# A change to a kernel

A Trainium2 kernel in raw Bass. Each change is traced through the code before it is run; then its result is given, and at the end why.

## The inputs

From the reference program:

~~~python
kernel_name = 'mk_seq_postln_d2_jaxref_r2_342a64'
~~~

The reference program's inputs, by name, type and shape:

~~~text
L0_attn_x: float32 [8, 1024, 512]
L0_attn_Wq: float32 [512, 128]
L0_attn_bq: float32 [128]
L0_attn_Wk: float32 [512, 128]
L0_attn_bk: float32 [128]
L0_attn_Wv: float32 [512, 128]
L0_attn_bv: float32 [128]
L0_attn_Wa: float32 [512, 1]
L0_attn_ba: float32 [1]
L0_attn_Wb: float32 [512, 1]
L0_attn_bb: float32 [1]
L0_attn_Wg: float32 [512, 128]
L0_attn_bg: float32 [128]
L0_attn_Wo: float32 [128, 512]
L0_attn_bo: float32 [512]
L0_ffn_qweights: int32 [6, 512, 512]
L0_ffn_scales: float32 [6, 512, 32]
L0_ffn_biases: float32 [6, 512]
L0_ffn_lora_a: float32 [6, 32, 512]
L0_ffn_lora_b: float32 [6, 512, 32]
L0_ffn_ln_gamma: float32 [3, 512]
L0_ffn_ln_beta: float32 [3, 512]
L1_attn_Wq: float32 [512, 512]
L1_attn_Wkv: float32 [512, 128]
L1_attn_Wk: float32 [128, 512]
L1_attn_Wv: float32 [128, 0]
L1_attn_Wo: float32 [512, 512]
L1_attn_q_g: float32 [32]
L1_attn_k_g: float32 [32]
L1_ffn_U1: float32 [512, 128]
L1_ffn_V1: float32 [128, 2048]
L1_ffn_b1: float32 [2048]
L1_ffn_U2: float32 [2048, 128]
L1_ffn_V2: float32 [128, 512]
L1_ffn_b2: float32 [512]
~~~

## The kernel

This version passes the check below. Parts that the changes do not touch are left out, as marked.

~~~python
from contextlib import ExitStack
import concourse.bass as bass
from concourse import mybir
F32 = mybir.dt.float32
F32R = mybir.dt.float32r
I32 = mybir.dt.int32
U8 = mybir.dt.uint8
ALU = mybir.AluOpType
ACT = mybir.ActivationFunctionType
P = 128
LN_EPS = 1e-5
LO_ROW = 32
def wait(eng, sem, value):
    if isinstance(value, int) and value <= 0:
        return
    eng.wait_ge(sem, value)
# ... lines 17 to 23 left out
def delta_rule_layer(nc, x, w, consts, masks, x1):
# ... lines 25 to 27 left out
    GB = 4
    GROUPS = batches // GB
    CHUNKS = steps // P
    LEVELS = P.bit_length() - 1
# ... lines 32 to 35 left out
    with nc.cleanup_on_exit(), ExitStack() as ctx:
# ... lines 37 to 45 left out
        minus_half = sb("minus_half", [P, GB])
        eps = sb("eps", [P, GB])
        ident = ident4[:, 0, :]
# ... lines 49 to 61 left out
        khat = per_group("khat", [P, GB, P])
        bv = per_group("bv", [P, GB, P])
        qkT = per_group("qkT", [P, GB, 3, P])
        qkA = per_group("qkA", [P, GB, 2, P])
        DT = per_group("DT", [P, GB, P])
        A = per_group("A", [P, GB, P])
        XZ = per_group("XZ", [P, GB, 2, P])
        S = per_group("S", [P, GB, 2, P])
        xT_hi = sb("xT_hi", [P, GB, KT, P], F32R)
        xT_lo = sb("xT_lo", [P, GB, KT, P], F32R)
        qkv = sb("qkv", [P, GB, 3 * P])
        sq = sb("sq", [P, P])
        ss = sb("ss", [P, GB])
        ss_floor = sb("ss_floor", [P, GB])
        rn = sb("rn", [P, GB])
        rnb = sb("rnb", [P, GB])
        ab = sb("ab", [P, GB, 2])
        kb = sb("kb", [P, GB, P])
# ... lines 80 to 84 left out
        MnT = sb("MnT", [P, GB, P])
        W = [sb(f"W{i}", [P, GB, P]) for i in range(LEVELS)]
# ... lines 87 to 89 left out
        PT = sb("PT", [P, GB, P])
# ... lines 91 to 94 left out
        stats = sb("stats", [P, GB, 6])
# ... lines 96 to 100 left out
        p_tr = [bank("p_tr0"), bank("p_tr1")]
        p_pj = [bank("p_pj0"), bank("p_pj1")]
        p_small = bank("p_small")
        p_wide = bank("p_wide")
        p_pair = [bank("p_pair0"), bank("p_pair1")]
        wide = p_wide[:, :].rearrange("p (s n) -> p s n", s=GB)
        small = p_small[:, :].rearrange("p (s n) -> p s n", s=GB)
        pair = [p[:, :].rearrange("p (s z n) -> p s z n", s=2, z=2) for p in p_pair]
# ... lines 109 to 118 stand in the diff
            Y_ps W_done Z_ps Z_done X_ps X_done inverse_ps inverse_done KS_ps bR_done U_ps UT_ps wU_done UT_done PT_ps PT_done
            S_ps S_done O_ps og_done ogT_ps ogT_hi_done ogT_lo_done attn_ps z_done stats_done mv_done
            veps_done rstd_done x1_done x1_out""".split()
        s_ = {n: sem(n) for n in names}
        x_in_dma = [sem(f"x_in_dma{g}") for g in range(GROUPS)]
        x_res_dma = [sem(f"x_res_dma{g}") for g in range(GROUPS)]
# ... lines 125 to 140 stand in the diff
                    if what in pieces and not recurrence:
                        pieces[what](c, g, i)
                    elif what in pieces and prior is not None:
                        pieces[what](*prior, i)
            preparation(0, 0, None)
            preparation(0, 1, (0, 0))
            with eng.Fori(1, CHUNKS) as c:
                preparation(c, 0, (c - 1, 1))
                preparation(c, 1, (c, 0))
            for what, i, recurrence in ORDER:
                if what in pieces and recurrence:
                    pieces[what](CHUNKS - 1, 1, i)
        @block.sync
        def _(sp):
# ... lines 155 to 157 left out
            sp.dma_start(mask[:, :, :], masks.rearrange("p (l n) -> p l n", l=LEVELS)).then_inc(s_["mask_in"], 16)
# ... lines 159 to 162 left out
            def store(c, g):
                wait(sp, s_["x1_done"], GB * (GROUPS * c + g + 1))
                sp.dma_start(rows(x1, c, g), z[:, :, :]).then_inc(s_["x1_out"], 16)
            with sp.Fori(0, CHUNKS - 1) as c:
                for g in range(GROUPS):
                    wait(sp, s_["xT_ps"], GB * (GROUPS * c + g + 1))
# ... lines 169 to 172 left out
            for g in range(GROUPS):
                store(CHUNKS - 1, g)
            sp.wait_ge(s_["x1_out"], 16 * GROUPS * CHUNKS)
        @block.gpsimd
        def _(pool):
            nc.gpsimd.memset(w_ab[:, :, :].bitcast(F32), 0.0).then_inc(s_["w_ab_zero"], 1)
            nc.gpsimd.memset(minus_half[:, :], -0.5).then_inc(s_["filled"], 1)
# ... lines 180 to 184 left out
            nc.gpsimd.memset(a_first[:, :, :], 0.0).then_inc(s_["filled"], 1)
            for g in range(GROUPS):
                nc.gpsimd.memset(S[g][:, :, :, :], 0.0).then_inc(s_["filled"], 1)
            pool.wait_ge(s_["consts_in"], 16)
# ... lines 189 to 209 stand in the diff
                pool.wait_ge(s_["veps_done"], done)
                nc.gpsimd.tensor_tensor(rstd[:, s:s + 1], veps[:, s:s + 1], minus_half[:, s:s + 1], ALU.pow).then_inc(s_["rstd_done"], 1)
            def residual(s):
                def piece(c, g, _):
                    if s == 0:
                        pool.wait_ge(x_res_dma[g], 16 * c + 16)
# ... lines 216 to 222 stand in the diff
                act.dma_start(w_st[:, :, j * P:(j + 1) * P], w[name].rearrange("(k p) c -> p k c", p=P)).then_inc(s_["w_in"], 16)
            for j, name in enumerate(("Wa", "Wb")):
                act.dma_start(w_st[:, :, PROJ + j:PROJ + j + 1], w[name].rearrange("(k p) c -> p k c", p=P), allow_slow_non_contiguous=True).then_inc(s_["w_in"], 16)
            act.dma_start(wo_st[:, :], w["Wo"]).then_inc(s_["w_in"], 16)
            at = 0
            for name in ("bq", "bk", "bv", "bg"):
                size = w[name].shape[0]
                act.dma_start(b_all[:, at:at + size], w[name].unsqueeze(0).to_broadcast([P, size])).then_inc(s_["b_in"], 16)
                at += size
            act.dma_start(bo_all[:, :], w["bo"].unsqueeze(0).to_broadcast([P, dim])).then_inc(s_["bo_in"], 16)
            for row, name in enumerate(("ba", "bb")):
                act.dma_start(b_ab[row:row + 1, :], w[name].unsqueeze(0)).then_inc(s_["b_in"], 16)
            act.wait_ge(s_["w_in"], 16 * 7)
            nc.scalar.activation(w_hi[:, :, :], w_st[:, :, :], ACT.Copy).then_inc(s_["w_hi_done"], 1)
            nc.scalar.activation(wo_hi[:, :], wo_st[:, :], ACT.Copy).then_inc(s_["w_hi_done"], 1)
            act.wait_ge(s_["b_in"], B_IN)
            act.wait_ge(s_["bank_written"], 2)
            def seed(c, g, s):
                n = GROUPS * c + g
                if s < 2:
                    wait(act, s_["z_done"], GB * (n - 1) - 1 + s)
                else:
                    act.wait_ge(s_["proj_done"], GB * n + s - 1)
                nc.scalar.activation(p_pj[s % 2][:, :], b_all[:, :], ACT.Copy).then_inc(s_["seeded"], 1)
            def xT(c, g, s):
# ... lines 248 to 259 stand in the diff
                act.wait_ge(s_["ab_ps"], GROUPS * c + g + 1)
                nc.scalar.activation(ab_low[:, :, :], p_ab_parts[LO_ROW:, :, :], ACT.Copy).then_inc(s_["ab_low_done"], 1)
                act.wait_ge(s_["ab_sum_done"], GROUPS * c + g + 1)
                nc.scalar.activation(ab_row[:, :, :], ab_sum[:, :, :], ACT.Sigmoid, bias=b_ab[:, :]).then_inc(s_["ab_row_done"], 1)
                nc.scalar.activation(a_rest[:, :, 1:], ab_sum[:, :, 1:], ACT.Sigmoid, bias=b_ab[:, :]).then_inc(s_["ab_row_done"], 1)
            def decay(c, g, _):
                act.wait_ge(s_["abT_ps"], GROUPS * c + g + 1)
                nc.scalar.activation(ab[:, :, :], p_ab, ACT.Copy).then_inc(s_["ab_done"], 1)
# ... lines 268 to 278 stand in the diff
            def Y(c, g, i):
                for h in range(2):
                    act.wait_ge(s_["Z_ps"], 2 * ((LEVELS - 1) * (GROUPS * c + g) + i - 1) + h + 1)
                    nc.scalar.activation(XZ[g][:, 2 * h:2 * h + 2, 1, :], pair[h][:, :, 1, :], ACT.Copy).then_inc(s_["Z_done"], 1)
            def X(c, g, i):
                for h in range(2):
                    act.wait_ge(s_["X_ps"], 2 * ((LEVELS - 2) * (GROUPS * c + g) + i - 1) + h + 1)
                    nc.scalar.activation(XZ[g][:, 2 * h:2 * h + 2, 0, :], pair[h][:, :, 0, :], ACT.Copy).then_inc(s_["X_done"], 1)
            def inverse(c, g, _):
# ... lines 288 to 294 stand in the diff
            nc.vector.tensor_tensor(w_lo[:, :, :], w_st[:, :, 0:PROJ], as_f32(w_hi[:, :, 0:PROJ]), ALU.subtract).then_inc(s_["w_lo_done"], 1)
            dve.wait_ge(s_["w_ab_zero"], 1)
            nc.vector.tensor_copy(w_ab[:, :, 0:2], w_st[:, :, PROJ:]).then_inc(s_["w_ab_done"], 1)
            nc.vector.tensor_tensor(w_ab[:, :, LO_ROW:], w_st[:, :, PROJ:], as_f32(w_hi[:, :, PROJ:]), ALU.subtract).then_inc(s_["w_ab_done"], 1)
# ... lines 299 to 301 left out
            def xT(c, g, s):
                dve.wait_ge(s_["xT_hi_done"], GB * (GROUPS * c + g) + s + 1)
                nc.vector.tensor_tensor(xT_lo[:, s, :, :], tr4[s % 2], as_f32(xT_hi[:, s, :, :]),
                                        ALU.subtract).then_inc(s_["xT_lo_done"], 1)
# ... lines 306 to 336 stand in the diff
                wait_apart(dve, s_["M_ps"], GROUPS * c + g + 1, settled)
                nc.vector.copy_predicated(W[0][:, :, :], mask[:, 0:1, :].to_broadcast([P, GB, P]), wide).then_inc(s_["W0_done"], 1)
            def Y(c, g, i):
                for h in range(2):
                    wait_apart(dve, s_["Y_ps"], 2 * ((LEVELS - 1) * (GROUPS * c + g) + i - 1) + h + 1, settled)
                    nc.vector.copy_predicated(W[i][:, 2 * h:2 * h + 2, :], mask[:, i:i + 1, :].to_broadcast([P, 2, P]),
# ... lines 343 to 349 stand in the diff
                dve.wait_ge(s_["U_ps"], GROUPS * c + g + 1)
                nc.vector.tensor_tensor(wU[:, :, :], pair4[0], DT[g][:, :, P - 1:P].to_broadcast([P, GB, P]), ALU.mult).then_inc(s_["wU_done"], 1)
            def PT_(c, g, _):
                dve.wait_ge(s_["PT_ps"], GROUPS * c + g + 1)
                nc.vector.tensor_tensor(PT[:, :, :], wide, DT[g][:, :, :], ALU.mult).then_inc(s_["PT_done"], 1)
            def O(c, g, _):
                n = GROUPS * c + g
                dve.wait_ge(s_["O_ps"], n + 1)
                nc.vector.tensor_tensor(og[:, :, :], small, gate[g][:, :, :], ALU.mult).then_inc(s_["og_done"], 1)
                for s in range(GB):
                    dve.wait_ge(s_["S_ps"], 2 * n + s // 2 + 1)
                    nc.vector.scalar_tensor_tensor(S[g][:, s, :, :], S[g][:, s, :, :], A[g][:, s, P - 1:P], pair[s // 2][:, s % 2, :, :],
                                                   ALU.mult, ALU.add).then_inc(s_["S_done"], 1)
            def ogT(c, g, _):
                dve.wait_ge(s_["ogT_hi_done"], GROUPS * c + g + 1)
                nc.vector.tensor_tensor(ogT_lo[:, :, :], small, as_f32(ogT_hi[:, :, :]), ALU.subtract).then_inc(s_["ogT_lo_done"], 1)
            def z_(c, g, s):
                n = GROUPS * c + g
                if s == 0:
                    dve.wait_ge(s_["res_done"], GB * n + GB)
# ... lines 370 to 375 stand in the diff
                nc.vector.bn_aggr(mv[:, s, :], stats[:, s, :]).then_inc(s_["mv_done"], 1)
            def norm(c, g, s):
                done = GB * (GROUPS * c + g) + s + 1
                dve.wait_ge(s_["mv_done"], done)
# ... lines 380 to 387 stand in the diff
            pe.wait_ge(s_["filled"], FILLED)
            mm = nc.tensor.matmul
            for i in range(2):
                mm(p_pj[i][:, :], ident, ident4[:, :, :].rearrange("p s n -> p (s n)"), start=True, stop=True).then_inc(s_["bank_written"], 1)
            def xT(c, g, s):
# ... lines 393 to 397 left out
                for k in range(KT):
                    last = nc.tensor.transpose(tr4[s % 2][:, k, :], x_in[g][:, s, k * P:(k + 1) * P], ident)
                last.then_inc(s_["xT_ps"], 1)
            def proj(c, g, s):
                n = GROUPS * c + g
                if isinstance(n, int) and n == s == 0:
                    pe.wait_ge(s_["w_lo_done"], 2)
                pe.wait_ge(s_["xT_lo_done"], GB * n + s + 1)
                pe.wait_ge(s_["seeded"], GB * n + s + 1)
                out, cols = p_pj[s % 2][:, :], slice(0, PROJ)
                for k in range(KT):
                    mm(out, xT_hi[:, s, k, :], w_hi[:, k, cols], start=False, stop=False, skip_group_check=True)
                    mm(out, xT_hi[:, s, k, :], w_lo[:, k, cols], start=False, stop=False, skip_group_check=True)
                    last = mm(out, xT_lo[:, s, k, :], w_hi[:, k, cols], start=False, stop=k == KT - 1, skip_group_check=True)
# ... lines 412 to 418 stand in the diff
                for k in range(KT):
                    mm(p_ab_parts, w_ab[:, k, :], xT_hi[:, :, k, :], start=k == 0, stop=False, skip_group_check=True)
                    last = mm(p_ab_row, w_ab[:, k, 0:2], xT_lo[:, :, k, :], start=False, stop=k == KT - 1, skip_group_check=True)
                last.then_inc(s_["ab_ps"], 1)
            def decay(c, g, _):
                n = GROUPS * c + g
                settled = (s_["filled"], FILLED)
                if not (isinstance(n, int) and n == 0):
                    wait_apart(pe, s_["PT_done"], n, settled)
                wait_apart(pe, s_["ab_row_done"], 2 * n + 2, settled)
                for s in range(GB):
                    last = nc.tensor.transpose(p_ab[:, s, :], ab_row[:, s, :], ident[0:2, 0:2])
# ... lines 431 to 451 stand in the diff
                pe.wait_ge(s_["MnT_done"], n + 1)
                pe.wait_ge(s_["scan_done"], 2 * n + 2)
                for s in range(GB):
                    last = nc.tensor.transpose(wide[:, s, :], MnT[:, s, :], ident)
                last.then_inc(s_["M_ps"], 1)
            def Y(c, g, i):
                n = GROUPS * c + g
                if i == 1:
                    pe.wait_ge(s_["W0_done"], n + 1)
                    wait(pe, s_["S_done"], GB * n)
                for h in range(2):
                    if i > 1:
                        pe.wait_ge(s_["X_done"], 2 * ((LEVELS - 2) * n + i - 2) + h + 1)
                    X = W[0] if i == 1 else XZ[g][:, :, 0, :]
                    for s in (2 * h, 2 * h + 1):
                        last = mm(halves[h][:, s % 2, :], MnT[:, s, :], X[:, s, :], start=True, stop=True)
                    last.then_inc(s_["Y_ps"], 1)
                    for s in (2 * h, 2 * h + 1):
                        last = nc.tensor.transpose(pair[h][:, s % 2, 1, :], X[:, s, :], ident)
                    last.then_inc(s_["Z_ps"], 1)
            def X(c, g, i):
                e = 2 * ((LEVELS - 1) * (GROUPS * c + g) + i - 1)
                for h in range(2):
                    pe.wait_ge(s_["Z_done"], e + h + 1)
                    pe.wait_ge(s_["W_done"], e + h + 1)
                    for s in (2 * h, 2 * h + 1):
                        last = mm(pair[h][:, s % 2, 0, :], XZ[g][:, s, 1, :], W[i][:, s, :], start=True, stop=True)
                    last.then_inc(s_["X_ps"], 1)
            def inverse(c, g, i):
                e = 2 * ((LEVELS - 1) * (GROUPS * c + g) + i - 1)
                for h in range(2):
                    pe.wait_ge(s_["Z_done"], e + h + 1)
                    pe.wait_ge(s_["W_done"], e + h + 1)
                    for s in (2 * h, 2 * h + 1):
                        last = mm(pair[h][:, s % 2, 0, :], W[i][:, s, :], XZ[g][:, s, 1, :], start=True, stop=True)
                    last.then_inc(s_["inverse_ps"], 1)
            def KS(c, g, _):
                n = GROUPS * c + g
                pe.wait_ge(s_["qkA_done"], n + 1)
                wait(pe, s_["S_done"], GB * (n - 1))
                for s in range(GB):
                    last = mm(wide[:, s, :], qkA[g][:, s, 1, :], S[g][:, s, 1, :], start=True, stop=True)
                last.then_inc(s_["KS_ps"], 1)
            def U(c, g, _):
# ... lines 496 to 498 left out
                for s in range(GB):
                    last = mm(pair4[1][:, s, :], bR[:, s, :], XZ[g][:, s, 1, :], start=True, stop=True)
                last.then_inc(s_["UT_ps"], 1)
                for s in range(GB):
                    last = mm(pair4[0][:, s, :], XZ[g][:, s, 1, :], bR[:, s, :], start=True, stop=True)
                last.then_inc(s_["U_ps"], 1)
            def PT_(c, g, _):
                pe.wait_ge(s_["UT_done"], GROUPS * c + g + 1)
                for s in range(GB):
                    last = mm(wide[:, s, :], UT[:, s, :], qkT[g][:, s, 0, :], start=True, stop=True)
# ... lines 509 to 516 stand in the diff
                for s in range(GB):
                    last = mm(small[:, s, :], PT[:, s, :], khat[g][:, s, :], start=False, stop=s == GB - 1, skip_group_check=True)
                last.then_inc(s_["O_ps"], 1)
            def S_(c, g, _):
                n = GROUPS * c + g
                pe.wait_ge(s_["wU_done"], n + 1)
                for s in range(GB):
                    mm(pair[s // 2][:, s % 2, 0, :], wU[:, s, :], khat[g][:, s, :], start=True, stop=True)
                    last = mm(pair[s // 2][:, s % 2, 1, :], khat[g][:, s, :], wU[:, s, :], start=True, stop=True)
                    if s % 2:
                        last.then_inc(s_["S_ps"], 1)
            def ogT(c, g, _):
                pe.wait_ge(s_["og_done"], GROUPS * c + g + 1)
                for s in range(GB):
                    last = nc.tensor.transpose(small[:, s, :], og[:, s, :], ident)
                last.then_inc(s_["ogT_ps"], 1)
            def attn(c, g, s):
                n = GROUPS * c + g
# ... lines 535 to 540 stand in the diff
                mm(out, ogT_lo[:, s, :], wo_hi[:, :], start=False, stop=True).then_inc(s_["attn_ps"], 1)
            run(pe, {"xT": xT, "ab": ab_, "proj": proj, "decay": decay, "qkT": qkT_, "kk": kk, "M": M, "Y": Y, "X": X, "inverse": inverse,
                     "KS": KS, "U": U, "PT": PT_, "S": S_, "O": O, "ogT": ogT, "attn": attn})
def quantised_mlp_layer(nc, x1, w, consts, x3):
    rows_total, dim = x1.shape
    KT = dim // P
    LAYERS, _, RANK = w["lora_b"].shape
    GROUPS = w["scales"].shape[2]
    BLOCKS = LAYERS // 2
    R = 512
    RT = R // P
    STREAMS = 2
# ... lines 553 to 555 left out
    with nc.cleanup_on_exit(), ExitStack() as ctx:
# ... lines 557 to 563 left out
        ident = sb("ident", [P, P])
# ... lines 565 to 576 left out
        with ExitStack() as prep:
# ... lines 578 to 585 left out
            names = """small_in la_in b_in unit_done lbT_ps lbT_done
                dequant_done lbT_now_done lora_ps w_done wT_ps W_hi_done W_lo_done""".split()
# ... lines 588 to 594 left out
            def _(sp):
                sp.dma_start(ident[:, :], consts[:, 0:P]).then_inc(s_["small_in"], 16)
                sp.dma_start(lb[:, :, :, :], w["lora_b"].rearrange("l (k p) r -> p l k r", p=P)).then_inc(s_["small_in"], 16)
                sp.dma_start(scale[:, :, :, :], w["scales"].rearrange("l (k p) g -> p l k g", p=P)).then_inc(s_["small_in"], 16)
                def layer(l):
                    for k in range(KT):
                        wait(sp, s_["dequant_done"], KT * l - KT + k + 1)
# ... lines 602 to 608 left out
            def _(act):
                act.dma_start(la[:, :, :], w["lora_a"].rearrange("l r d -> r l d")).then_inc(s_["la_in"], 16)
                for i, l in enumerate(BIAS_LAYERS):
                    act.dma_start(b_all[:, i, :], w["biases"][l:l + 1, :].to_broadcast([P, dim])).then_inc(s_["b_in"], 16)
# ... lines 613 to 616 left out
                for l in range(LAYERS):
                    act.wait_ge(s_["lbT_ps"], l + 1)
                    nc.scalar.activation(lbT[:, l, :], lora_bank[l % 2][0:RANK, :], ACT.Copy).then_inc(s_["lbT_done"], 1)
                def lora_of(l):
                    wait(act, s_["lora_ps"], KT * l)
                    nc.scalar.activation(lbT_now[:, :].unsqueeze(1), lbT[:, bass.ds(l, 1), :], ACT.Copy).then_inc(s_["lbT_now_done"], 1)
                def high_parts(l):
                    for k in range(KT):
                        act.wait_ge(s_["wT_ps"], KT * l + k + 1)
                        nc.scalar.activation(W_hi[:, bass.ds(l, 1), :, k * P:(k + 1) * P], wT_bank[k][:, :].rearrange("p (l k n) -> p l k n", l=1, k=KT),
                                             ACT.Copy).then_inc(s_["W_hi_done"], 1)
# ... lines 628 to 634 left out
            def _(dve):
                dve.wait_ge(*SMALL_IN)
                nc.vector.tensor_scalar(unit[:, :, :, :], scale[:, :, :, :], 1.0 / QUANT_STEP, None, ALU.mult).then_inc(s_["unit_done"], 1)
                dve.wait_ge(s_["unit_done"], 1)
                def dequant(l, k):
                    dve.wait_ge(q_in[k], 16 * l + 16)
                    wait(dve, s_["wT_ps"], KT * l - KT + k + 1)
                    nc.vector.scalar_tensor_tensor(
                        w_row[:, k, :].rearrange("p (g n) -> p g n", g=GROUPS), q_st[:, k, :].rearrange("p (g n) -> p g n", g=GROUPS), QUANT_STEP,
                        unit[:, bass.ds(l, 1), k, :].rearrange("p l g -> p (l g)").unsqueeze(2).to_broadcast([P, GROUPS, dim // GROUPS]),
                        ALU.subtract, ALU.mult).then_inc(s_["dequant_done"], 1)
# ... lines 646 to 667 left out
            def _(pe):
                pe.wait_ge(*SMALL_IN)
                for l in range(LAYERS):
                    wait(pe, s_["lbT_done"], l - 1)
# ... lines 672 to 676 left out
                def lora(l, k):
# ... lines 678 to 681 left out
                    nc.tensor.matmul(lora_bank[k][:, :].unsqueeze(1), lbT_now[:, k * P:(k + 1) * P], la[:, bass.ds(l, 1), :], start=True, stop=True).then_inc(s_["lora_ps"], 1)
                def transposed(l, k):
                    pe.wait_ge(s_["w_done"], KT * l + k + 1)
                    wait(pe, s_["W_lo_done"], KT * l - KT + k + 1)
# ... lines 686 to 703 left out
        stats = per_stream("stats", [P, RT, 6])
# ... lines 705 to 707 left out
        minus_half = sb("minus_half", [P, RT])
        names = """seeded x_out xT_ps h_part h_hi_done h_lo_done h_biased lin_ps stats_done mv_done var_done
            rstd_done lin_read yT_ps gelu_done g_lo_done mlp_ps h_new z_ps z_done x3_done""".split()
        S = [{n: sem(f"{n}_{m}") for n in names} for m in range(STREAMS)]
# ... lines 712 to 715 left out
        ORDER = []
# ... lines 717 to 748 left out
        def moved(order, piece, after):
            order = [p for p in order if p != piece]
# ... lines 751 to 758 left out
        def run(eng, stages, order):
            for what, m, b, i, behind in order:
                if not behind and what in stages:
                    stages[what](0, m, b, i)
            with eng.Fori(1, STEPS) as t:
                for what, m, b, i, behind in order:
                    if what in stages:
                        stages[what](t - behind, m, b, i)
            for what, m, b, i, behind in order:
                if behind and what in stages:
                    stages[what](STEPS - 1, m, b, i)
        PRODUCTS = [piece for piece in ORDER if piece[0] in ("up", "down", "leave")]
        assert len(PRODUCTS) % len(lin) == 0
        lin_of = {piece[:4]: lin[n % len(lin)] for n, piece in enumerate(PRODUCTS)}
        def lin_free(eng, t, *piece):
            n = [p[:4] for p in PRODUCTS].index(piece) - len(lin)
            what, m, b, i, behind = PRODUCTS[n]
# ... lines 776 to 779 left out
            wait(eng, S[m][signal], count)
        SEED_AHEAD = 2
        ORDER_ACT = []
        for n, piece in enumerate(ORDER):
            if piece in PRODUCTS:
                what, m, b, i, behind = PRODUCTS[(PRODUCTS.index(piece) + SEED_AHEAD) % len(PRODUCTS)]
# ... lines 786 to 795 left out
        def _(sp):
            def load(t, m):
                sp.wait_ge(S[m]["z_ps"], RT * t)
                sp.dma_start(x_in[m][:, :, :], rows(x1, t, m)).then_inc(x_in_dma[m], 16)
            def load_residual(t, m):
                sp.wait_ge(S[m]["yT_ps"], KT * BLOCKS * (t + 1))
                sp.dma_start(y[m][:, :, :], rows(x1, t, m)).then_inc(y_in_dma[m], 16)
            def store(t, m):
                sp.wait_ge(S[m]["x3_done"], RT * t + RT)
                sp.dma_start(rows(x3, t, m), y[m][:, :, :]).then_inc(S[m]["x_out"], 16)
# ... lines 806 to 815 left out
            for m in range(STREAMS):
                sp.wait_ge(S[m]["x_out"], 16 * STEPS)
        @block.gpsimd
        def _(pool):
            nc.gpsimd.memset(minus_half[:, :], -0.5).then_inc(filled, 1)
            def scale_of(t, m, b, r, factor, add):
# ... lines 822 to 825 left out
                nc.gpsimd.tensor_scalar(var[m][:, c], v, factor, add, ALU.mult, ALU.add).then_inc(s["var_done"], 1)
                pool.wait_ge(s["var_done"], n)
                nc.gpsimd.tensor_tensor(rstd[m][:, c], var[m][:, c], minus_half[:, c], ALU.pow).then_inc(s["rstd_done"], 1)
# ... lines 829 to 834 left out
        def _(act):
            def enter(t, m, b, k):
                s = S[m]
                act.wait_ge(s["xT_ps"], KT * t + k + 1)
                nc.scalar.activation(h_hi[m][:, k, :], tr[k][:, :], ACT.Copy).then_inc(s["h_hi_done"], 1)
# ... lines 840 to 845 left out
            def down(t, m, b, k):
# ... lines 847 to 851 left out
                nc.scalar.activation(h_hi[m][:, k, :], h(m, k), ACT.Copy).then_inc(s["h_hi_done"], 1)
            def seed(t, m, b, r):
                lin_free(act, t, "up", m, b, r)
                nc.scalar.activation(lin_of["up", m, b, r][:, :], b_all[:, BIAS_LAYERS.index(2 * b), :], ACT.Copy).then_inc(S[m]["seeded"], 1)
# ... lines 856 to 862 left out
        def _(dve):
            dve.wait_ge(filled, 1)
            def split_h(t, m, at, k, src):
                s = S[m]
                dve.wait_ge(s["h_hi_done"], KT * (BLOCKS * t + at) + k + 1)
                nc.vector.tensor_tensor(h_lo[m][:, k, :], src, as_f32(h_hi[m][:, k, :]), ALU.subtract).then_inc(s["h_lo_done"], 1)
            def enter(t, m, b, k):
                split_h(t, m, 0, k, tr[k][:, :])
            def row_stats(t, m, b, r, src):
                s = S[m]
                n = RT * ((BLOCKS + 1) * t + b) + r
                nc.vector.bn_stats(stats[m][:, r, :], src).then_inc(s["stats_done"], 1)
                wait_apart(dve, s["stats_done"], n + 1, (filled, 1))
                nc.vector.bn_aggr(mv[m][:, r, :], stats[m][:, r, :]).then_inc(s["mv_done"], 1)
            def up(t, m, b, r):
# ... lines 878 to 880 left out
                if b == 0 and r == 0:
                    wait(dve, s["x_out"], 16 * t)
                for e in ([r - 1] if r else []) + ([r] if r == RT - 1 else []):
# ... lines 884 to 886 left out
                    nc.vector.tensor_scalar(y[m][:, e, :], lin_of["up", m, b, e][:, :], mv[m][:, e, 0:1], rstd[m][:, e:e + 1],
                                            ALU.subtract, ALU.mult).then_inc(s["lin_read"], 1)
# ... lines 889 to 906 left out
            def leave(t, m, b, r):
# ... lines 908 to 914 left out
                for e in ([r - 1] if r else []) + ([r] if r == RT - 1 else []):
# ... lines 916 to 918 left out
                    nc.vector.tensor_scalar(y[m][:, e, :], y[m][:, e, :], mv[m][:, e, 0:1], rstd[m][:, e:e + 1],
                                            ALU.subtract, ALU.mult).then_inc(s["x3_done"], 1)
            run(dve, {"enter": enter, "up": up, "turn": turn, "down": down, "leave": leave}, ORDER_DVE)
        @block.tensor
        def _(pe):
            mm = nc.tensor.matmul
            def enter(t, m, b, k):
# ... lines 926 to 928 left out
                if m == 0:
                    wait(pe, S[1]["g_lo_done"], KT * (BLOCKS * t - 1) + k + 1)
                else:
                    pe.wait_ge(S[0]["h_lo_done"], KT * BLOCKS * t + k + 1)
# ... lines 933 to 947 left out
            def turn(t, m, b, k):
# ... lines 949 to 951 left out
                if m == 1:
                    pe.wait_ge(S[0]["g_lo_done"], KT * (BLOCKS * t + b) + k + 1)
                elif b > 0:
                    pe.wait_ge(S[1]["g_lo_done"], KT * (BLOCKS * t + b - 1) + k + 1)
                else:
                    pe.wait_ge(S[1]["h_lo_done"], KT * BLOCKS * t + k + 1)
# ... lines 958 to 971 left out
            def down(t, m, b, j):
# ... lines 973 to 975 left out
                down_part(t, m, b, j, range(headed, KT)).then_inc(S[m]["mlp_ps"], 1)
# ... lines 977 to 987 left out
            def leave_residual(t, m, b, r):
                lin_free(pe, t, "leave", m, b, r)
                if r == 0:
                    pe.wait_ge(S[m]["h_biased"], KT * t + KT)
# ... lines 992 to 994 left out
            def leave(t, m, b, r):
# ... lines 996 to 998 left out
                leave_part(t, m, b, r, range(headed, KT)).then_inc(S[m]["z_ps"], 1)
# ... lines 1000 to 1007 left out
def low_rank_mlp_layer(nc, x3, w, consts, out):
# ... lines 1009 to 1013 left out
    RT = R // P
# ... lines 1015 to 1021 left out
    with nc.cleanup_on_exit(), ExitStack() as ctx:
# ... lines 1023 to 1034 left out
        ident = sb("ident", [P, P])
        eps = sb("eps", [P, RT])
        minus_half = sb("minus_half", [P, RT])
# ... lines 1038 to 1050 left out
        stats = sb("stats", [P, RT, 6])
# ... lines 1052 to 1061 left out
        s_ = {n: sem(n) for n in names}
# ... lines 1063 to 1081 left out
        def _(sp):
            sp.dma_start(ident[:, :], consts[:, 0:P]).then_inc(s_["ident_in"], 16)
# ... lines 1084 to 1111 left out
        def _(pool):
            nc.gpsimd.memset(eps[:, :], LN_EPS).then_inc(s_["filled"], 1)
            nc.gpsimd.memset(minus_half[:, :], -0.5).then_inc(s_["filled"], 1)
            pool.wait_ge(*FILLED)
            def scale(t, i, r):
# ... lines 1117 to 1120 left out
                nc.gpsimd.tensor_tensor(rstd[:, r:r + 1], veps[:, r:r + 1], minus_half[:, r:r + 1], ALU.pow).then_inc(s_["rstd_done"], 1)
            def residual(t, i):
                pool.wait_ge(x_res_dma[i], 16 * t + 16)
                for r in range(RT):
                    nc.gpsimd.tensor_tensor(x_res[i][:, r, :], x_res[i][:, r, :], b2_all[:, :], ALU.add).then_inc(s_["res_done"], 1)
            def leave(t, i):
                for r in range(RT):
                    scale(t, i, r)
                for r in range(RT):
                    wait_apart(pool, s_["rstd_done"], RT * (2 * t + i) + r + 1, FILLED)
                    nc.gpsimd.tensor_scalar(z[i][:, r, :], z[i][:, r, :], mv[:, r, 0:1], rstd[:, r:r + 1],
                                            ALU.subtract, ALU.mult).then_inc(s_["x_done"], 1)
# ... lines 1133 to 1141 left out
        def _(act):
            act.dma_start(b1[:, :], w["b1"].rearrange("(k p) -> p k", p=P), allow_slow_non_contiguous=True).then_inc(s_["b1_in"], 16)
            act.dma_start(b2_all[:, :], w["b2"].unsqueeze(0).to_broadcast([P, dim])).then_inc(s_["b2_in"], 16)
            def weight(n):
                act.wait_ge(w_in[n], 16)
                nc.scalar.activation(w_hi[n][:], w_st[n][:], ACT.Copy).then_inc(s_["w_hi_done"], 1)
            def enter(u, k):
                act.wait_ge(s_["xT_ps"], KT * u + k + 1)
                nc.scalar.activation(xT_hi[:, k, :], p_io[k % 2][:, :], ACT.Copy).then_inc(s_["xT_hi_done"], 1)
            def enter_p(u, i):
                act.wait_ge(s_["p_ps"], u + 1)
                nc.scalar.activation(p_hi[i][:, :], p_p[:, :], ACT.Copy).then_inc(s_["p_hi_done"], 1)
            def leave_q(u, i):
                act.wait_ge(s_["g_used"], FT * u + FT)
                nc.scalar.activation(q_hi[:, :], p_q[i][:, :], ACT.Copy).then_inc(s_["q_hi_done"], 1)
# ... lines 1157 to 1182 left out
        def _(dve):
# ... lines 1184 to 1195 left out
            def leave(t, i, r):
                u = 2 * t + i
                n = RT * u + r + 1
                if r == 0:
                    dve.wait_ge(s_["res_done"], RT * u + RT)
                    wait(dve, x_out[i], 16 * t)
# ... lines 1202 to 1204 left out
                if r == 0:
                    wait(dve, s_["x_done"], RT * u)
                nc.vector.bn_stats(stats[:, r, :], z[i][:, r, :]).then_inc(s_["stats_done"], 1)
                wait_apart(dve, s_["stats_done"], n, FILLED)
                nc.vector.bn_aggr(mv[:, r, :], stats[:, r, :]).then_inc(s_["mv_done"], 1)
# ... lines 1210 to 1236 left out
            for r in range(RT):
# ... lines 1238 to 1240 left out
                nc.vector.tensor_scalar(z[1][:, r, :], z[1][:, r, :], mv[:, r, 0:1], rstd[:, r:r + 1],
                                        ALU.subtract, ALU.mult).then_inc(s_["x_done"], 1)
        @block.tensor
        def _(pe):
            mm = nc.tensor.matmul
# ... lines 1246 to 1250 left out
            def enter(t, i, k):
# ... lines 1252 to 1256 left out
                else:
                    wait(pe, s_["z_done"], RT * (u - 1) - 1 + k)
# ... lines 1259 to 1266 left out
            def q_part(u, i, e):
                pe.wait_ge(s_["g_lo_done"], FT * u + e + 1)
                if e == 0:
                    wait(pe, s_["q_lo_done"], u - 1)
# ... lines 1271 to 1339 left out
~~~

## The check

Each version is built for the chip and then run in the instruction-level simulator with its race detector on. The run must end, and the outputs must be finite and agree with the reference within bounds. A version can fail by a data race, a semaphore race, a deadlock, NaN or inf, wrong values, a read of memory that it has not written, or a refusal by the build. The simulator fills memory that was never written with NaN and refuses most reads of bytes that still belong to an earlier tile. The race detector takes semaphore waits and drains, with what follows from them, as order. Queue order serves between TensorE's matmuls and transposes, except in the row-tile case below; on another engine it does not order a compute instruction's write after an earlier compute instruction's read, whatever the distance. It also counts as data races, when nothing orders them, two engines on one PSUM bank and 32-partition quadrant, reads included; two matmuls from different row tiles of one tiling mode into one bank and quadrant; and two Pool instructions in which different Q7 cores both read or both write the same 16 partitions, the cores being counted from each operand's start partition. A wait on an engine's compute instruction covers its earlier compute instructions. Most reads of SBUF or PSUM bytes last written under another tensor's name are refused, padding included.

## Change 1, to the kernel above

~~~diff
--- before.py
+++ after.py
@@ -109,10 +109,10 @@
         pair4 = [p[:, :].rearrange("p (s n) -> p s n", s=GB) for p in p_pair]
         tr4 = [p[:, :].rearrange("p (s n) -> p s n", s=GB) for p in p_tr]
         halves = [p[:, 0:2 * P].rearrange("p (s n) -> p s n", s=2) for p in (p_wide, p_tr[1])]
-        p_ab_row = p_small[0:2, :].rearrange("p (s n) -> p s n", s=GB)
-        p_ab_parts = p_small[0:LO_ROW + 2, :].rearrange("p (s n) -> p s n", s=GB)
-        p_ab = p_small[:, 0:2 * GB].rearrange("p (s z) -> p s z", z=2)
+        p_ab_row = p_tr[0][0:2, :].rearrange("p (s n) -> p s n", s=GB)
+        p_ab_parts = p_tr[0][0:LO_ROW + 2, :].rearrange("p (s n) -> p s n", s=GB)
         p_a0 = p_tr[1][:, 0:GB]
+        p_ab = p_tr[0][:, 0:2 * GB].rearrange("p (s z) -> p s z", z=2)
         names = """consts_in mask_in w_ident w_in b_in bo_in res_done w_hi_done w_lo_done w_ab_zero w_ab_done ab_low_done ab_sum_done bank_written seeded filled
             xT_ps xT_hi_done xT_lo_done ab_ps ab_row_done abT_ps row_zero proj_ps sq_done floor_done proj_done ab_done rn_done kbv_done
             qkT_ps qkT_done abc_ps a_first_done scan_done qkA_done kk_ps MnT_done M_ps W0_done
@@ -125,16 +125,16 @@
         block = ctx.enter_context(nc.Block())
         def rows(dram, c, g):
             return dram[g * GB:(g + 1) * GB, bass.ds(c * P, P), :].rearrange("b p d -> p b d")
-        ORDER = [
-            ("xT", 0, False), ("xT", 1, False), ("KS", 0, True), ("proj", 0, False), ("U", 0, True),
-            ("xT", 2, False), ("proj", 1, False), ("PT", 0, True), ("xT", 3, False), ("S", 0, True),
-            ("ab", 0, False), ("proj", 2, False), ("proj", 3, False), ("decay", 0, False), ("O", 0, True),
-            ("qkT", 0, False), ("ogT", 0, True), ("kk", 0, False), ("attn", 0, True), ("M", 0, False),
-            ("attn", 1, True), ("Y", 1, False), ("z", 0, True), ("X", 1, False)]
-        for i in range(2, LEVELS):
-            ORDER += [("Y", i, False)]
-            ORDER += [("attn", i, True)] * (i < GB) + [("z", i - 1, True)] * (i - 1 < GB) + [("norm", i - 2, True)] * (i - 2 < GB)
-            ORDER += [("X" if i < LEVELS - 1 else "inverse", i, False)]
+        def order(text):
+            pieces = []
+            for word in text.split():
+                what, i = word.rstrip("'").split(".")
+                pieces.append((what, int(i), word.endswith("'")))
+            return pieces
+        ORDER = order("""
+            xT.0 xT.1 KS.0' proj.0 sq.0 copy.0 U.0' xT.2 proj.1 sq.1 copy.1 PT.0' xT.3 S.0' O.0' ab.0 root.0 proj.2 sq.2 copy.2 ogT.0' decay.0 kh.0
+            proj.3 sq.3 root.1 qkT.0 copy.3 qkT.1 attn.0' A.0 kh.1 kk.0 qkT.2 qkT.3 qkA.0 attn.1' bv.0 z.0' kk.1 attn.2' z.1' MnT.0 M.0 attn.3' W0.0
+            Y.1 z.2' X.1 Y.2 z.3' stats.0' X.2 Y.3 stats.1' norm.0' X.3 Y.4 stats.2' norm.1' X.4 Y.5 stats.3' norm.2' X.5 Y.6 norm.3' inverse.6""")
         def run(eng, pieces):
             def preparation(c, g, prior):
                 for what, i, recurrence in ORDER:
@@ -189,21 +189,25 @@
             for i in range(LEVELS):
                 nc.gpsimd.tensor_copy(W[i][:, :, :], ident4[:, :, :]).then_inc(s_["w_ident"], 1)
             pool.wait_ge(s_["filled"], FILLED)
-            def decay(c, g, _):
-                n = GROUPS * c + g
-                pool.wait_ge(s_["floor_done"], n + 1)
-                nc.gpsimd.tensor_tensor(rn[:, :], ss_floor[:, :], minus_half[:, :], ALU.pow).then_inc(s_["rn_done"], 1)
-                pool.wait_ge(s_["rn_done"], 2 * n + 1)
+            def root(c, g, h):
+                n = GROUPS * c + g
+                half = slice(2 * h, 2 * h + 2)
+                pool.wait_ge(s_["floor_done"], 2 * n + h + 1)
+                nc.gpsimd.tensor_tensor(rn[:, half], ss_floor[:, half], minus_half[:, half], ALU.pow).then_inc(s_["rn_done"], 1)
+            def kh(c, g, h):
+                n = GROUPS * c + g
+                half = slice(2 * h, 2 * h + 2)
+                pool.wait_ge(s_["rn_done"], 4 * n + 2 * h + 1)
                 pool.wait_ge(s_["ab_done"], n + 1)
-                nc.gpsimd.tensor_tensor(rnb[:, :], rn[:, :], ab[:, :, 1], ALU.mult).then_inc(s_["rn_done"], 1)
-            def qkT_(c, g, _):
+                nc.gpsimd.tensor_tensor(rnb[:, half], rn[:, half], ab[:, half, 1], ALU.mult).then_inc(s_["rn_done"], 1)
+            def qkA_(c, g, _):
                 n = GROUPS * c + g
                 pool.wait_ge(s_["qkT_done"], GB * n + GB)
                 pool.wait_ge(s_["scan_done"], 2 * n + 2)
                 nc.gpsimd.tensor_tensor(
                     qkA[g][:, :, :, :], qkT[g][:, :, 0:2, :],
                     A[g][:, :, :].unsqueeze(2).to_broadcast([P, GB, 2, P]), ALU.mult).then_inc(s_["qkA_done"], 1)
-            def z_(c, g, s):
+            def stats_(c, g, s):
                 done = GB * (GROUPS * c + g) + s + 1
                 pool.wait_ge(s_["mv_done"], done)
                 nc.gpsimd.tensor_tensor(veps[:, s:s + 1], mv[:, s, 1:2], eps[:, s:s + 1], ALU.add).then_inc(s_["veps_done"], 1)
@@ -216,7 +220,7 @@
                     nc.gpsimd.tensor_tensor(x_res[g][:, s, :], x_res[g][:, s, :], bo_all[:, :], ALU.add).then_inc(s_["res_done"], 1)
                 return piece
             pool.wait_ge(s_["bo_in"], 16)
-            run(pool, {"KS": residual(0), "U": residual(1), "PT": residual(2), "S": residual(3), "decay": decay, "qkT": qkT_, "z": z_})
+            run(pool, {"KS": residual(0), "U": residual(1), "PT": residual(2), "S": residual(3), "root": root, "kh": kh, "qkA": qkA_, "stats": stats_})
         @block.scalar
         def _(act):
             for j, name in enumerate(("Wq", "Wk", "Wv", "Wg")):
@@ -248,12 +252,13 @@
                 act.wait_ge(s_["xT_ps"], GB * (GROUPS * c + g) + s + 1)
                 nc.scalar.activation(xT_hi[:, s, :, :], tr4[s % 2], ACT.Copy).then_inc(s_["xT_hi_done"], 1)
                 seed(c, g, s)
-            def proj(c, g, s):
+            def square(c, g, s):
                 n = GROUPS * c + g
                 act.wait_ge(s_["proj_ps"], GB * n + s + 1)
                 wait(act, s_["sq_done"], GB * n + s)
                 nc.scalar.activation(sq[:, :], p_pj[s % 2][:, P:2 * P], ACT.Square,
                                      accum_out=ss[:, s:s + 1]).then_inc(s_["sq_done"], 1)
+            def copy_(c, g, s):
                 nc.scalar.activation(qkv[:, s, :], p_pj[s % 2][:, 0:3 * P], ACT.Copy)
                 nc.scalar.activation(gate[g][:, s, :], p_pj[s % 2][:, 3 * P:4 * P], ACT.Sigmoid).then_inc(s_["proj_done"], 1)
             def ab_(c, g, _):
@@ -268,11 +273,10 @@
             def U(c, g, _):
                 act.wait_ge(s_["UT_ps"], GROUPS * c + g + 1)
                 nc.scalar.activation(UT[:, :, :], pair4[1], ACT.Copy).then_inc(s_["UT_done"], 1)
-            def qkT_(c, g, _):
-                for s in range(GB):
-                    act.wait_ge(s_["qkT_ps"], GB * (GROUPS * c + g) + s + 1)
-                    nc.scalar.activation(qkT[g][:, s, :, :], p_tr[s % 2][:, 0:3 * P].rearrange("p (j n) -> p j n", j=3),
-                                         ACT.Copy).then_inc(s_["qkT_done"], 1)
+            def qkT_(c, g, s):
+                act.wait_ge(s_["qkT_ps"], GB * (GROUPS * c + g) + s + 1)
+                nc.scalar.activation(qkT[g][:, s, :, :], p_tr[s % 2][:, 0:3 * P].rearrange("p (j n) -> p j n", j=3),
+                                     ACT.Copy).then_inc(s_["qkT_done"], 1)
             def ogT(c, g, _):
                 act.wait_ge(s_["ogT_ps"], GROUPS * c + g + 1)
                 nc.scalar.activation(ogT_hi[:, :, :], small, ACT.Copy).then_inc(s_["ogT_hi_done"], 1)
@@ -288,7 +292,7 @@
                 for h in range(2):
                     act.wait_ge(s_["inverse_ps"], 2 * (GROUPS * c + g) + h + 1)
                     nc.scalar.activation(XZ[g][:, 2 * h:2 * h + 2, 1, :], pair[h][:, :, 0, :], ACT.Copy).then_inc(s_["inverse_done"], 1)
-            run(act, {"xT": xT, "ab": ab_, "decay": decay, "proj": proj, "U": U, "qkT": qkT_, "ogT": ogT, "Y": Y, "X": X, "inverse": inverse})
+            run(act, {"xT": xT, "ab": ab_, "decay": decay, "sq": square, "copy": copy_, "U": U, "qkT": qkT_, "ogT": ogT, "Y": Y, "X": X, "inverse": inverse})
         @block.vector
         def _(dve):
             dve.wait_ge(s_["w_hi_done"], 2)
@@ -306,31 +310,38 @@
             def ab_(c, g, _):
                 dve.wait_ge(s_["ab_low_done"], GROUPS * c + g + 1)
                 nc.vector.tensor_tensor(ab_sum[:, :, :], p_ab_row, ab_low[:, :, :], ALU.add).then_inc(s_["ab_sum_done"], 1)
+            def root(c, g, h):
+                n = GROUPS * c + g
+                half = slice(2 * h, 2 * h + 2)
+                dve.wait_ge(s_["sq_done"], GB * n + 2 * h + 2)
+                nc.vector.tensor_scalar(ss_floor[:, half], ss[:, half], 1e-24, None, ALU.max).then_inc(s_["floor_done"], 1)
             def decay(c, g, _):
                 n = GROUPS * c + g
-                dve.wait_ge(s_["sq_done"], GB * n + GB)
-                nc.vector.tensor_scalar(ss_floor[:, :], ss[:, :], 1e-24, None, ALU.max).then_inc(s_["floor_done"], 1)
                 dve.wait_ge(s_["abc_ps"], n + 1)
                 nc.vector.tensor_copy(a_first[:, :, 0], p_a0).then_inc(s_["a_first_done"], 1)
                 nc.vector.tensor_tensor_scan(DT[g][:, :, :].rearrange("p s n -> p (s n)"), p_wide[:, :],
                                              ident4[:, :, :].rearrange("p s n -> p (s n)"), 0.0, ALU.mult, ALU.add).then_inc(s_["scan_done"], 1)
-                dve.wait_ge(s_["proj_done"], GB * n + GB)
-                dve.wait_ge(s_["rn_done"], 2 * n + 2)
-                k = qkv[:, :, P:2 * P]
-                nc.vector.tensor_tensor(kb[:, :, :], k, rnb[:, :].unsqueeze(2).to_broadcast([P, GB, P]), ALU.mult).then_inc(s_["kbv_done"], 1)
-                nc.vector.tensor_tensor(khat[g][:, :, :], k, rn[:, :].unsqueeze(2).to_broadcast([P, GB, P]), ALU.mult).then_inc(s_["kbv_done"], 1)
-            def qkT_(c, g, _):
+            def kh(c, g, h):
+                n = GROUPS * c + g
+                half = slice(2 * h, 2 * h + 2)
+                dve.wait_ge(s_["proj_done"], GB * n + 2 * h + 2)
+                dve.wait_ge(s_["rn_done"], 4 * n + 2 * h + 2)
+                k = qkv[:, half, P:2 * P]
+                nc.vector.tensor_tensor(kb[:, half, :], k, rnb[:, half].unsqueeze(2).to_broadcast([P, 2, P]), ALU.mult).then_inc(s_["kbv_done"], 1)
+                nc.vector.tensor_tensor(khat[g][:, half, :], k, rn[:, half].unsqueeze(2).to_broadcast([P, 2, P]), ALU.mult).then_inc(s_["kbv_done"], 1)
+            def A_(c, g, _):
                 n = GROUPS * c + g
                 dve.wait_ge(s_["a_first_done"], n + 1)
                 nc.vector.tensor_tensor_scan(A[g][:, :, :].rearrange("p s n -> p (s n)"), p_wide[:, :],
                                              a_first[:, :, :].rearrange("p s n -> p (s n)"), 0.0, ALU.mult, ALU.add).then_inc(s_["scan_done"], 1)
+            def bv_(c, g, _):
                 nc.vector.tensor_tensor(bv[g][:, :, :], qkv[:, :, 2 * P:3 * P], ab[:, :, 1:2].to_broadcast([P, GB, P]), ALU.mult).then_inc(s_["kbv_done"], 1)
-            def kk(c, g, _):
-                n = GROUPS * c + g
-                dve.wait_ge(s_["kk_ps"], n + 1)
+            def MnT_(c, g, _):
+                n = GROUPS * c + g
+                dve.wait_ge(s_["kk_ps"], 2 * n + 2)
                 dve.wait_ge(s_["scan_done"], 2 * n + 1)
-                nc.vector.scalar_tensor_tensor(MnT[:, :, :], tr4[0], -1.0, DT[g][:, :, :], ALU.mult, ALU.mult).then_inc(s_["MnT_done"], 1)
-            def M(c, g, _):
+                nc.vector.scalar_tensor_tensor(MnT[:, :, :], small, -1.0, DT[g][:, :, :], ALU.mult, ALU.mult).then_inc(s_["MnT_done"], 1)
+            def W0(c, g, _):
                 if isinstance(c, int) and (c, g) == (0, 0):
                     dve.wait_ge(s_["w_ident"], LEVELS)
                     dve.wait_ge(s_["mask_in"], 16)
@@ -343,7 +354,7 @@
                                               halves[h]).then_inc(s_["W_done"], 1)
             def KS(c, g, _):
                 n = GROUPS * c + g
-                dve.wait_ge(s_["kbv_done"], 3 * n + 3)
+                dve.wait_ge(s_["kbv_done"], 5 * n + 5)
                 dve.wait_ge(s_["KS_ps"], n + 1)
                 nc.vector.tensor_tensor(bR[:, :, :], bv[g][:, :, :], wide, ALU.subtract).then_inc(s_["bR_done"], 1)
             def U(c, g, _):
@@ -370,6 +381,8 @@
                     wait(dve, s_["x1_out"], 16 * n)
                 dve.wait_ge(s_["attn_ps"], GB * n + s + 1)
                 nc.vector.tensor_tensor(z[:, s, :], p_pj[s % 2][:, :], x_res[g][:, s, :], ALU.add).then_inc(s_["z_done"], 1)
+            def stats_(c, g, s):
+                n = GROUPS * c + g
                 dve.wait_ge(s_["z_done"], GB * n + s + 1)
                 nc.vector.bn_stats(stats[:, s, :], z[:, s, :]).then_inc(s_["stats_done"], 1)
                 wait_apart(dve, s_["stats_done"], GB * n + s + 1, settled)
@@ -380,8 +393,8 @@
                 dve.wait_ge(s_["rstd_done"], done)
                 nc.vector.tensor_scalar(z[:, s, :], z[:, s, :], mv[:, s, 0:1], rstd[:, s:s + 1],
                                         ALU.subtract, ALU.mult).then_inc(s_["x1_done"], 1)
-            run(dve, {"xT": xT, "ab": ab_, "decay": decay, "qkT": qkT_, "kk": kk, "M": M, "Y": Y, "KS": KS, "U": U, "PT": PT_, "O": O,
-                      "ogT": ogT, "z": z_, "norm": norm})
+            run(dve, {"xT": xT, "ab": ab_, "root": root, "decay": decay, "kh": kh, "A": A_, "bv": bv_, "MnT": MnT_, "W0": W0, "Y": Y, "KS": KS, "U": U, "PT": PT_, "O": O,
+                      "ogT": ogT, "z": z_, "stats": stats_, "norm": norm})
         @block.tensor
         def _(pe):
             pe.wait_ge(s_["consts_in"], 16)
@@ -412,7 +425,6 @@
                 last.then_inc(s_["proj_ps"], 1)
             def ab_(c, g, _):
                 n = GROUPS * c + g
-                wait(pe, s_["ogT_lo_done"], n - 1)
                 pe.wait_ge(s_["xT_lo_done"], GB * n + GB)
                 if isinstance(n, int) and n == 0:
                     pe.wait_ge(s_["w_ab_done"], 2)
@@ -431,21 +443,24 @@
                 last.then_inc(s_["abT_ps"], 1)
                 mm(p_wide[:, :], row_a[:, :], a_rest[:, :, :].rearrange("p s n -> p (s n)"), start=True, stop=True)
                 mm(p_a0, row_a[:, :], ab_row[:, :, 0], start=True, stop=True).then_inc(s_["abc_ps"], 1)
-            def qkT_(c, g, _):
-                n = GROUPS * c + g
-                pe.wait_ge(s_["kbv_done"], 3 * n + 2)
-                pe.wait_ge(s_["a_first_done"], n + 1)
-                for s in range(GB):
-                    if s >= 2:
-                        pe.wait_ge(s_["qkT_done"], GB * n + s - 1)
-                    for j, src in enumerate((qkv[:, s, 0:P], kb[:, s, :], khat[g][:, s, :])):
-                        last = nc.tensor.transpose(p_tr[s % 2][:, j * P:(j + 1) * P], src, ident)
-                    last.then_inc(s_["qkT_ps"], 1)
-            def kk(c, g, _):
-                n = GROUPS * c + g
-                pe.wait_ge(s_["qkT_done"], GB * n + GB)
-                for s in range(GB):
-                    last = mm(tr4[0][:, s, :], qkT[g][:, s, 2, :], qkT[g][:, s, 1, :], start=True, stop=True)
+            def qkT_(c, g, s):
+                n = GROUPS * c + g
+                if s % 2 == 0:
+                    pe.wait_ge(s_["kbv_done"], 5 * n + s + 2)
+                if s == 0:
+                    pe.wait_ge(s_["ab_sum_done"], n + 1)
+                if s == 1:
+                    pe.wait_ge(s_["a_first_done"], n + 1)
+                if s >= 2:
+                    pe.wait_ge(s_["qkT_done"], GB * n + s - 1)
+                for j, src in enumerate((qkv[:, s, 0:P], kb[:, s, :], khat[g][:, s, :])):
+                    last = nc.tensor.transpose(p_tr[s % 2][:, j * P:(j + 1) * P], src, ident)
+                last.then_inc(s_["qkT_ps"], 1)
+            def kk(c, g, h):
+                n = GROUPS * c + g
+                pe.wait_ge(s_["qkT_done"], GB * n + 2 * h + 2)
+                for s in (2 * h, 2 * h + 1):
+                    last = mm(small[:, s, :], qkT[g][:, s, 2, :], qkT[g][:, s, 1, :], start=True, stop=True)
                 last.then_inc(s_["kk_ps"], 1)
             def M(c, g, _):
                 n = GROUPS * c + g
@@ -509,8 +524,6 @@
                 last.then_inc(s_["PT_ps"], 1)
             def O(c, g, _):
                 n = GROUPS * c + g
-                if not isinstance(n, int) or n < GROUPS * CHUNKS - 1:
-                    pe.wait_ge(s_["ab_done"], n + 2)
                 for s in range(GB):
                     mm(small[:, s, :], qkA[g][:, s, 0, :], S[g][:, s, 0, :], start=s == 0, stop=False, skip_group_check=True)
                 pe.wait_ge(s_["PT_done"], n + 1)
@@ -535,6 +548,8 @@
                 pe.wait_ge(s_["ogT_lo_done"], n + 1)
                 if s >= 2:
                     pe.wait_ge(s_["z_done"], GB * n + s - 1)
+                elif not isinstance(n, int) or n < GROUPS * CHUNKS - 1:
+                    pe.wait_ge(s_["proj_done"], GB * n + GB + s + 3)
                 out = p_pj[s % 2][:, :]
                 mm(out, ogT_hi[:, s, :], wo_hi[:, :], start=True, stop=False)
                 mm(out, ogT_hi[:, s, :], wo_lo[:, :], start=False, stop=False)
~~~

### Trace

1. Hunks, in order.
 - PSUM views: `p_ab_row`, `p_ab_parts` and `p_ab` move from bank `p_small` to `p_tr[0]`.
 - `ORDER` becomes a parsed string with finer pieces; `O.0'` and `ogT.0'` now come before `decay.0`.
 - Pool: `decay` splits into `root` and `kh` halves (`floor_done` 2 per group, `rn_done` 4); `qkT` is renamed `qkA`, `z` becomes `stats`.
 - ACT: `proj` splits into `sq` and `copy`; `qkT` runs per s.
 - DVE: `root`, `decay`, `kh`, `A`, `bv`, `MnT`, `W0`, `stats`; `kbv_done` 5 per group; MnT reads `small`.
 - PE: `ab_` loses its `ogT_lo_done` wait; `qkT` per s; `kk` per half into `small`, with `kk_ps` 2 per group; `O` loses its `ab_done` wait; `attn` gains a `proj_done` wait.

2. Parsing. `"U.0'".rstrip("'").split(".")` gives U and 0, recurrence True. `LEVELS` is 7, so Y.1 to Y.6, X.1 to X.5 and inverse.6 cover the former list. Every new name appears in the `run` dictionaries of the engines that define it. `settled` in `stats_` is the name that `Y` on DVE also uses without a local definition, so it belongs to the enclosing block; that line itself is left out.

3. Queue orders per preparation.
 - PE: xT0 xT1 KS' proj0 U' xT2 proj1 PT' xT3 S' O' ab proj2 ogT' decay proj3 qkT0 qkT1 attn0' kk0 qkT2 qkT3 attn1' kk1 attn2' M attn3' Y1 X1 and so on.
 - ACT: xT0 xT1 sq0 copy0 U' xT2 sq1 copy1 xT3 ab sq2 copy2 ogT' decay sq3 qkT0 copy3 qkT1 qkT2 qkT3, then Y and X.
 - DVE: xT0 xT1 KS' U' xT2 PT' xT3 O' ab root0 ogT' decay kh0 root1 A kh1 bv z0' z1' MnT W0 Y1 z2' Y2 z3' stats0' and so on.
 - Pool: four residuals, root0 kh0 root1 kh1 qkA, stats.

4. Bank `p_tr[0]`: does `ab` overwrite xT.2 while it is read? PE waits `xT_lo_done` at 4n+4, which covers DVE's reads and, through `xT_hi_done`, ACT's. `ab` writes partitions 0 to 33. ACT reads 32 to 33, then DVE reads 0 to 1 after `ab_low_done`, then ACT increments `ab_row_done` after `ab_sum_done`. PE decay waits `ab_row_done` 2n+2 before the `p_ab` transposes, so both reads are closed.

5. Does qkT.0 overwrite `p_ab` before ACT has copied it? PE waits `kbv_done` 5n+2, met by DVE kh.0, which waited `rn_done` 4n+2, met by Pool kh.0, which waited `ab_done` n+1. Ordered. qkT.1 writes `p_tr[1]`, where `p_a0` lies; it waits `a_first_done` n+1. qkT.2 and qkT.3 wait `qkT_done` 4n+1 and 4n+2.

6. Next writes of these banks. xT.0 of n+1 needs ACT's read of qkT.2: kk.1 already waited `qkT_done` 4n+4. xT.1 follows halves[1], whose DVE reads `inverse` covers by `W_done`. xT.2 and xT.3 come after proj.0 and proj.1, which waited `xT_lo_done`. The left-out lines in xT are not needed for this. Y.1's halves[1] follows kk.1's wait as well.

7. Bank `p_small`. kk.0 follows the prior group's ogT', read by ACT and DVE. attn.0' stands before kk.0 on PE and waits `ogT_lo_done`, and DVE's subtract waited `ogT_hi_done`; both reads are closed. For n=0 there is no earlier user in the recurrence. kk.0 and kk.1 write disjoint columns, each with start and stop, and DVE reads only at `kk_ps` 2n+2, so no read meets a write in the bank. The next write, O', comes after M, which waited `MnT_done`. O' starts at s=0 only, which by the Trainium skill's PSUM page clears the bits of the whole bank on all four quadrants, so s=1 to 3 overwrite and the PT products add. No other PE write to `small` stands inside O'. The removed `ab_done` and `ogT_lo_done` waits guarded a sharing that is gone.

8. Bank `p_wide`. PT' is read by DVE; O' and decay both wait `PT_done`. Decay's product is scanned twice, for DT and A; M waits `scan_done` 2n+2 before it writes. Y.1 waits `W0_done`.

9. Banks `p_pj`. attn.0' writes bank 0 after proj.2 of the current group, read by sq.2 and copy.2. With prior n, it waits `proj_done` 4(n+1)+3, which is copy.2; attn.1' waits 4(n+1)+4, which is copy.3. In the final drain n equals GROUPS*CHUNKS-1 and the wait is skipped: PE already waited `kbv_done` 5n+4, and kh.1 waited `proj_done` 4n+4. The seeds: s=2 waits 4n+1 (copy.0), s=3 waits 4n+2 (copy.1), both earlier on ACT. For s=0 and n=1 no wait is emitted, yet ACT waited `Z_ps` after kh.1 had seen copy.3, so its own reads are closed.

10. `rn_done` counts: root.0 4n+1, kh.0 4n+2, root.1 4n+3, kh.1 4n+4. Pool kh waits 4n+2h+1 and DVE 4n+2h+2, matching. `floor_done` 2n+h+1 matches. `kbv_done`: 2, 4, 5 per group against waits 5n+2, 5n+4 and 5n+5. Each semaphore has one incrementing engine in `delta_rule_layer`.

11. Reuse of SBUF. Could Pool's root of n+1 overwrite `rn` while DVE kh of n reads it? Its `floor_done` wait is on a later DVE instruction and covers the read. `ss_floor` is rewritten after DVE saw `rn_done`. `ss` is rewritten by ACT after qkT.0 and qkT.2, whose chain passes kh. `qkv` and `ab` are read by bv on DVE; MnT follows it, then M, then `Z_ps`, which ACT waits on before the next copy.0. `kb`: DVE MnT waits `kk_ps`, covering PE's reads. `a_first`: W0 waits `M_ps`, which follows `scan_done`. `copy` has no `proj_ps` wait, but sq of the same s stands before it on ACT and holds that wait.

12. Deadlock. copy.3 stands behind ACT qkT.0. qkT.0 needs kh.0, which needs copy.1, sq.1 and decay, all earlier. attn.0' needs copy.2, earlier. kh.1 needs copy.3 and root.1, which needs sq.3, hence proj.3, before qkT.0 on PE. attn.2' needs z.0', whose DVE predecessors kh.1 and bv are reachable; kk.1 needs only ACT qkT.3. MnT needs kk.1, before attn.2'. M follows. z.2' needs Y.1 on DVE and attn.2'. O' needs PT_done and ogT' needs `og_done`, whose DVE predecessors come before ab. No cycle closes. The left-out sync loads and stores depend on xT and norm pieces that stay inside the same preparation.

13. Tail. stats.s waits `z_done`, Pool stats waits `mv_done`, norm waits `rstd_done`; z.0' waits `x1_out`, so `z`, `mv` and `stats` are reused only after norm.3'. Half slices keep shapes [P,2] and [P,2,P], and Pool touches SBUF only.

14. Weighing: no fault was found. The riskiest new access is qkT.0 writing over `p_ab` in `p_tr[0]`, closed by `pool.wait_ge(s_["ab_done"], n + 1)` in kh; next is attn.0' over `p_pj[0]`, closed by the new `proj_done` wait. Remaining doubt lies in left-out waits. The forecast is a pass.

Verdict before the run: it passes the check (chance of passing: 88 in 100).

### Result

The version passed the check. It also gave the right result on a Trainium2 chip.

## Why change 1 passed

A near version failed with a data race:

~~~text
PsumBankConflict: PSUM bank conflict (core 0): Activation READ(delta_p_tr1) and the earlier PE WRITE(delta_p_tr1) both use PSUM bank 1, partitions 0-31, and nothing orders them: the earlier instruction is PE instruction #68 and engine Activation is only synchronized with PE instructions through #66.
Prior Instruction I-1797 :  PE Matmult out=[dt.float32@delta_p_tr1_set:[[512, 128], [1, 4]]] in=[dt.float32@delta_ab_row_set:[[512, 2], [128, 4]], dt.float32@delta_row_a_set:[[128, 2], [1, 128]]] start_tensor_calc=True stop_tensor_calc=True tile_size=(32, 128) tile_position=(0, 0)  update:S[delta_abc_ps]++1
[cut]
~~~

From that version to this one:

~~~diff
--- before.py
+++ after.py
@@ -113,5 +113,5 @@
         p_ab_parts = p_tr[0][0:LO_ROW + 2, :].rearrange("p (s n) -> p s n", s=GB)
         p_a0 = p_tr[1][:, 0:GB]
-        p_ab = p_tr[1][:, 2 * GB:4 * GB].rearrange("p (s z) -> p s z", z=2)
+        p_ab = p_tr[0][:, 0:2 * GB].rearrange("p (s z) -> p s z", z=2)
         names = """consts_in mask_in w_ident w_in b_in bo_in res_done w_hi_done w_lo_done w_ab_zero w_ab_done ab_low_done ab_sum_done bank_written seeded filled
             xT_ps xT_hi_done xT_lo_done ab_ps ab_row_done abT_ps row_zero proj_ps sq_done floor_done proj_done ab_done rn_done kbv_done
~~~

The easiest place to break is `decay` on PE. Its transposes write `p_ab` and raise `abT_ps`, and without a further wait PE issues the `p_wide` product and then `mm(p_a0, row_a[:, :], ab_row[:, :, 0], ...)`. ACT waits only `abT_ps` before it reads `p_ab`, so its read can run beside the `p_a0` write.

The near version had `p_ab = p_tr[1][:, 2 * GB:4 * GB]`, in the bank of `p_a0`. The columns are disjoint, but the check counts two engines on one bank and quadrant, and the Trainium skill's PSUM page says a different address in the same bank and quadrant still collides. The message names PE #68, the write that raises `abc_ps`, against an Activation read of `p_tr1` by an engine ordered only through #66. The read is likely the copy of `p_ab`, and #66 likely the last transpose.

`p_ab = p_tr[0][:, 0:2 * GB]` keeps the two in separate banks. The next PE write to `p_tr[0]` is qkT.0, and it waits on `kbv_done`, whose chain runs through `rn_done` to `ab_done`, ACT's increment after the copy. In the kernel before the change `p_ab` lay in `p_small`, so the same pair was apart there too.

The trace in hindsight. Steps 4 and 5 carried the pass: they order the readers of `p_tr[0]` and close qkT.0 over `p_ab` through `ab_done`.

One risk was left unasked: ACT's read of `p_ab` beside decay's own `p_a0` write. Step 5 places `p_a0` in `p_tr[1]` but tests only the later qkT.1 against it. The separate banks close the point, and the near run shows that this placement matters.

Step 2 on `settled`, step 10's "Each semaphore has one incrementing engine" and step 12 on the sync loads rest partly on left-out lines. The pass settles those doubts for the simulator, and the separate chip run gave the right result.

To carry over. When a PSUM view is moved to another bank, check its reader against every write that the producing engine issues to that bank after the increment the reader waits on, disjoint columns included.
